# A change to a kernel

A Trainium2 kernel in raw Bass. Each change is traced through the code before it is run; then its result is given, and at the end why.

## The inputs

From the reference program:

~~~python
kernel_name = 'mk_decoder_postln_d2_seqx_r4_9e74df'
~~~

The reference program's inputs, by name, type and shape:

~~~text
x: float32 [2, 1024, 256]
ctx_1024: float32 [2, 154, 256]
mask_Bx1xS2_ik0: int32 [2, 1, 154]
L0_attn_basis_q: float32 [32, 256]
L0_attn_phase_q: float32 [256, 32]
L0_attn_amp_q: float32 [256, 32]
L0_attn_basis_k: float32 [32, 256]
L0_attn_phase_k: float32 [256, 32]
L0_attn_amp_k: float32 [256, 32]
L0_attn_basis_v: float32 [32, 256]
L0_attn_phase_v: float32 [256, 32]
L0_attn_amp_v: float32 [256, 32]
L0_attn_basis_o: float32 [32, 256]
L0_attn_phase_o: float32 [256, 32]
L0_attn_amp_o: float32 [256, 32]
L0_xattn_Wq: float32 [256, 256]
L0_xattn_Wk: float32 [256, 256]
L0_xattn_Wv: float32 [256, 256]
L0_xattn_Wo: float32 [256, 256]
L0_ffn_w1_w: float32 [1024, 256]
L0_ffn_w1_s: float32 [1024]
L0_ffn_w2_w: float32 [1024, 256]
L0_ffn_w2_s: float32 [1024]
L0_ffn_h1_w: float32 [1024, 1024]
L0_ffn_h1_s: float32 [1024]
L0_ffn_h2_w: float32 [1024, 1024]
L0_ffn_h2_s: float32 [1024]
L0_ffn_w3_w: float32 [256, 1024]
L0_ffn_w3_s: float32 [256]
L1_attn_Wk: float32 [256, 256]
L1_attn_bk: float32 [256]
L1_attn_Wv: float32 [256, 256]
L1_attn_bv: float32 [256]
L1_attn_Wq: float32 [256, 256]
L1_attn_bq: float32 [256]
L1_attn_Wkp: float32 [256, 256]
L1_attn_bkp: float32 [256]
L1_attn_Wqp: float32 [256, 256]
L1_attn_bqp: float32 [256]
L1_attn_phase_scale: float32 [256]
L1_attn_ln_g: float32 [256]
L1_attn_ln_b: float32 [256]
L1_attn_Wo: float32 [256, 256]
L1_attn_bo: float32 [256]
L1_xattn_Wq: float32 [256, 256]
L1_xattn_bq: float32 [256]
L1_xattn_Wk: float32 [256, 256]
L1_xattn_bk: float32 [256]
L1_xattn_Wv: float32 [256, 256]
L1_xattn_bv: float32 [256]
L1_xattn_Wo: float32 [256, 256]
L1_xattn_bo: float32 [256]
L1_ffn_index_b: int32 [512]
L1_ffn_index_t: int32 [512]
L1_ffn_sw1: float32 [128, 256]
L1_ffn_sb1: float32 [128]
L1_ffn_sw2: float32 [128, 256]
L1_ffn_sb2: float32 [128]
L1_ffn_sw3: float32 [256, 128]
L1_ffn_sb3: float32 [256]
L1_ffn_s_ln_g: float32 [128]
L1_ffn_s_ln_b: float32 [128]
L1_ffn_sg_w: float32 [1, 256]
L1_ffn_sg_b: float32 [1]
L1_ffn_eg_w: float32 [8, 256]
L1_ffn_eg_b: float32 [8]
L1_ffn_exp_bias: float32 [8]
L1_ffn_ew1: float32 [8, 128, 256]
L1_ffn_eb1: float32 [8, 128]
L1_ffn_ew2: float32 [8, 128, 256]
L1_ffn_eb2: float32 [8, 128]
L1_ffn_ew3: float32 [8, 256, 128]
L1_ffn_eb3: float32 [8, 256]
L1_ffn_sel_ln_g: float32 [128]
L1_ffn_sel_ln_b: float32 [128]
~~~

## The kernel

This version passes the check below. Parts that the changes do not touch are left out, as marked.

~~~python
from contextlib import ExitStack
import numpy as np
import concourse.bass as bass
from concourse import mybir
ALU = mybir.AluOpType
ACT = mybir.ActivationFunctionType
AX_X = mybir.AxisListType.X
F32 = mybir.dt.float32
F32R = mybir.dt.float32r
BF16 = mybir.dt.bfloat16
I32 = mybir.dt.int32
U32 = mybir.dt.uint32
P = 128
B = 2
S = 1024
D = 256
SK = 154
TOK = B * S
TILES = TOK // P
TPB = S // P
HEADS = 16
DH = D // HEADS
SLOTS = B * HEADS
CH = 512
CHUNKS = TOK // CH
HARM = 32
# ... lines 27 to 29 left out
MT = NMOE // P
# ... lines 31 to 33 left out
SCAN = 64
PROD = 6 * DH
# ... lines 36 to 41 stand in the diff
TWO_PI = 2.0 * np.pi
C1 = 6.28125
C2 = float((np.float32(TWO_PI - C1).view(np.uint32) & np.uint32(0xFFFFF000)).view(np.float32))
C3 = float(np.float32(TWO_PI - C1 - C2))
# ... lines 46 to 54 left out
def makers(nc, st, stage):
    def semaphore(name):
        USED.append(nc.alloc_semaphore(f"{stage}_{name}"))
        return USED[-1]
    return (semaphore,
            lambda name, shape, dt: st.enter_context(nc.sbuf_tensor(f"{stage}_{name}", shape, dt)),
            lambda name, shape, dt: st.enter_context(nc.psum_tensor(f"{stage}_{name}", shape, dt)))
# ... lines 62 to 66 left out
        eng.wait_ge(sem, count[0])
    return link
# ... lines 69 to 92 stand in the diff
            pool.wait_ge(zeroed, 1)
            pool.affine_select(out=G.ident[:], in_=G.ident[:], compare_op=ALU.not_equal, fill=1.0, base=0,
                               pattern=[[-1, P]], channel_multiplier=1).then_inc(zeroed, 1)
            pool.memset(G.halfpi[:], float(np.pi / 2)).then_inc(zeroed, 1)
            pool.wait_ge(zeroed, 3)
NB = 4
# ... lines 99 to 113 stand in the diff
            act.wait_ge(stored[j % NB], 16 * len(job.stores) * (j // NB))
        c = job.cols
        for out in (full[:, j % NB, 0:c], parts[:, j % NB, 0, 0:c]):
            act.activation(out, ps[:, j % NB, 0:c], ACT.Identity, bias=job.bias if job.bias is not None else 0.0,
                           scale=job.scale).then_inc(read, 1)
        act.wait_ge(read, 3 * j + 2)
        act.sem_inc(read, 1)
def split_rest(dve, jobs, full, parts, read, rest, split):
    for j, job in enumerate(jobs):
        c = job.cols
        f, p1, p2, p3 = full[:, j % NB, 0:c], *(parts[:, j % NB, n, 0:c] for n in range(3))
        dve.wait_ge(read, 3 * j + 3)
# ... lines 126 to 129 left out
        dve.tensor_tensor(p3, f, p2, ALU.subtract).then_inc(split, 1)
def split_store(sp, jobs, parts, split, stored):
    for j, job in enumerate(jobs):
        sp.wait_ge(split, j + 1)
        for a, b, dst in job.stores:
            sp.dma_start(dst, parts[:, j % NB, :, a:b]).then_inc(stored[j % NB], 16)
    for r in range(NB):
        sp.wait_ge(stored[r], 16 * sum(len(j.stores) for j in jobs[r::NB]))
def parts_view(dram, b, blk, a, n):
    return dram[:, b, blk * P:(blk + 1) * P, a:a + n].rearrange("t p c -> p t c")
def stage_project_self(nc, G):
    with ExitStack() as st:
        sem, sb, psum = makers(nc, st, "ps")
        resT = sb("resT", [96, TOK], F32)
        full = sb("split_full", [P, NB, CH], F32)
        parts = sb("split_parts", [P, NB, 3, CH], BF16)
        tmp = sb("cos_tmp", [96, 2, D], F32)
        ps = psum("ps_split", [P, NB, CH], F32)
        ps_res = psum("ps_res", [P, 2, CH], F32)
        ps_v = psum("ps_v", [P, 2, CH], F32)
        res_made, res_read, w_made, w_step, cos_done = sem("res_made"), sem("res_read"), sem("w_made"), sem("w_step"), sem("cos")
        made, read, rest, split = sem("made"), sem("read"), sem("rest"), sem("split")
# ... lines 152 to 159 stand in the diff
                                    None, [(0, CH, parts_view(dram, c // 2, blk, (c % 2) * CH, CH))]))
# ... lines 161 to 176 stand in the diff
                pe.matmul(ps_v[:, t % 2, 0:D], resT[64:96, t * P:(t + 1) * P], G.holo[64:96, 0, 0, :],
                          start=True, stop=True).then_inc(v_made, 1)
# ... lines 179 to 184 stand in the diff
                link(dve.tensor_scalar(k, k, ROUND, None, ALU.add))
                link(dve.tensor_scalar(k, k, -ROUND, None, ALU.add))
                for cst in (C1, C2, C3):
                    link(dve.scalar_tensor_tensor(ph, k, -cst, ph, ALU.mult, ALU.add))
                link(dve.tensor_scalar(ph, ph, float(np.pi / 2), PI_IN, ALU.add, ALU.min))
                link(dve.tensor_scalar(ph, ph, -PI_IN, None, ALU.max))
            dve.wait_ge(cos_done, 2)
            link(dve.tensor_tensor(G.holo[0:HARM, 0, 1, :], G.holo[0:HARM, 0, 1, :], G.holo[0:HARM, 1, 1, :], ALU.mult))
            dve.tensor_tensor(G.holo[0:96, 0, 0, :], G.holo[0:96, 0, 0, :], G.holo[0:96, 1, 0, :],
                              ALU.mult).then_inc(w_made, 1)
# ... lines 195 to 207 stand in the diff
                act.activation(G.V[:, b * HEADS:(b + 1) * HEADS, tau, :],
                               ps_v[:, t % 2, 0:D].rearrange("p (h d) -> p h d", d=DH), ACT.Copy).then_inc(v_read, 1)
# ... lines 210 to 215 stand in the diff
        full = sb("split_full", [P, NB, CH], F32)
        parts = sb("split_parts", [P, NB, 3, CH], BF16)
        qb = sb("q_bias", [P, 2], F32)
        ps = psum("ps_split", [P, NB, CH], F32)
        ps_v = psum("ps_v", [P, 2, CH], F32)
        made, read, rest, split = sem("made"), sem("read"), sem("rest"), sem("split")
        stored = [sem(f"stored{r}") for r in range(NB)]
        v_made, v_read, qb_made = sem("v_made"), sem("v_read"), sem("qb_made")
        jobs = []
        for blk in range(2):
# ... lines 226 to 249 left out
        def _(dve):
            if bq is not None:
                dve.tensor_scalar(qb[:], G.fvec[:, bq, :], scale, None, ALU.mult).then_inc(qb_made, 1)
            split_rest(dve, jobs, full, parts, read, rest, split)
            for j, (b, kt, a, n) in enumerate(vt):
                dve.wait_ge(v_made, j + 1)
                out = G.Vx[0:n, b * HEADS:(b + 1) * HEADS, kt, :]
                src = ps_v[0:n, j % 2, 0:D].rearrange("p (h d) -> p h d", d=DH)
                if bv_row is None:
                    dve.tensor_copy(out, src).then_inc(v_read, 1)
# ... lines 260 to 285 left out
def run_slots(eng, first, last, loop_from, loop_last, emit, u=4):
    for s in range(first, loop_from):
        emit(Slot(0, s, u))
    turns = (loop_last - loop_from + 1) // u
# ... lines 290 to 292 left out
    for s in range(loop_from + u * turns, last + 1):
        emit(Slot(0, s, u))
RUNS = [(0, 3 * DH, slice(0, 3), 0), (3 * DH, 2 * DH, slice(0, 2), 1), (5 * DH, DH, slice(0, 1), 2)]
LOADS = len(RUNS)
def load_queries(sp, n, stack, dram, ready):
    src = dram.rearrange("t b (h d) c -> t (b h) d c", d=DH)
    for row, rows, qp, kp in RUNS:
        sp.dma_start(stack[row:row + rows], src[qp, n.times(1)]).then_inc(ready, 16)
def load_keys(sp, n, stack, dram, ready):
    src = dram.rearrange("t b (h d) c -> t (b h) d c", d=DH)
# ... lines 303 to 316 stand in the diff
        q_stack = sb("q_stack", [P, 4, S], BF16)
        k_stack = sb("k_stack", [P, 4, S], BF16)
# ... lines 319 to 325 left out
        pscore = psum("ps_score", [P, 2, CH], F32)
        po = psum("ps_out", [P, CH], F32)
        pmisc = psum("ps_misc", [P, CH], F32)
        ready = [sem(f"stack{r}") for r in range(4)]
        rows_in = [sem(f"rows{r}") for r in range(4)]
        const, rows_set = sem("const"), sem("rows_set")
# ... lines 332 to 343 left out
        def _(sp):
            def rows(n):
# ... lines 346 to 352 stand in the diff
                    rows(s + 1)
                if s.c + 4 < SLOTS or not s.known():
                    sp.wait_ge(pv_done, s.times(NKT, NKT))
                    load(s + 4)
            def load(n):
                r = n.ring()
                load_queries(sp, n, q_stack[:, r, :], G.q_dram, ready[r])
# ... lines 360 to 366 stand in the diff
        def _(pool):
            link = linker(pool, const)
            link(pool.memset(values[:], 0.0))
            link(pool.memset(values[:, :, :, DH:DH + 1], 1.0))
            def copy_values(n):
                if not n.known() or n.c >= 4:
                    pool.wait_ge(pv_done, n.times(NKT, -3 * NKT))
                pool.tensor_copy(values[:, n.ring(), :, 0:DH], G.V[:, n.times(1), :, :]).then_inc(values_in, 1)
            run_slots(pool, 0, SLOTS - 1, 4, SLOTS - 1, copy_values)
        @block.tensor
        def _(pe):
            def max_unit(n, m):
                r = n.ring()
                if m == 0:
                    pe.wait_ge(ready[r], n.turn(32 * LOADS, 32 * LOADS))
                wait(pe, max_done, pos(n, (NKT, m - 1)))
                for h in range(2):
                    mm = pe.matmul(pm[:, m % 2, h * CH:(h + 1) * CH], q_stack[0:PROD, r, m * P:(m + 1) * P],
                                   k_stack[0:PROD, r, h * CH:(h + 1) * CH], start=True, stop=True)
                mm.then_inc(max_made, 1)
# ... lines 387 to 391 left out
            def score(s, t, h):
                r = s.ring()
                g = 2 * t + h
# ... lines 395 to 401 stand in the diff
                    pe.wait_ge(values_in, s.times(1, 1))
                    wait(pe, out_read, pos(s, (1, 0)))
# ... lines 404 to 415 left out
            def slot(s):
                known = s.known()
                first = known and s.c == 0
                for t in range(NKT):
                    score(s, t, 0)
# ... lines 421 to 436 stand in the diff
            max_turn(Slot(0, 0), None)
            run_slots(pe, 0, SLOTS - 1, 1, SLOTS - 4, slot)
# ... lines 439 to 441 left out
        def _(act):
            def slot(s):
                for t in range(NKT):
                    e = (s.c * NKT + t) % EB
                    for h in range(2):
# ... lines 447 to 449 left out
                        act.activation(probs[:, e, h * CH:(h + 1) * CH], pscore[:, h, :],
# ... lines 451 to 455 left out
                act.activation(out_raw[:, s.ring(2), :], po[:, 0:2 * P], ACT.Copy).then_inc(out_read, 1)
            run_slots(act, 0, SLOTS - 1, 1, SLOTS - 4, slot)
# ... lines 458 to 467 stand in the diff
                                  negate=True).then_inc(max_done, 1)
            def max_row(n, index):
# ... lines 470 to 477 left out
            def normalise(s, index):
# ... lines 479 to 481 left out
                dve.reciprocal(inv_sum[:, par], sums[:, :, :, DH:DH + 1]).then_inc(recip, 1)
                dve.wait_ge(recip, s.times(1, 1))
                dst = G.A[:, :, head_cols(s)].rearrange("p (j h) d -> p h j d", h=2)
# ... lines 485 to 502 left out
def stage_attention_cross(nc, G, tag):
    ktiles = [(0, P), (P, SK - P)]
    NKT = len(ktiles)
    RING = 8
    UNITS = 4
    QPU = TPB // UNITS
    with ExitStack() as st:
        sem, sb, psum = makers(nc, st, tag)
        q_stack = sb("q_stack", [P, RING, S], BF16)
        k_stack = sb("k_stack", [P, SLOTS, SK], BF16)
# ... lines 513 to 518 left out
        mask_f, mask_i, mask_b = sb("mask_f", [1, B, SK], F32), sb("mask_i", [1, B, SK], I32), sb("mask_b", [1, B, SK], BF16)
        pm = psum("ps_max", [P, 2, CH], F32)
        pscore = psum("ps_score", [P, NKT, 2 * CH], F32)
        po = psum("ps_out", [P, CH], F32)
# ... lines 523 to 529 stand in the diff
        score_made, exp_done, pv_done = sem("score"), sem("exp"), sem("pv")
        out_read, values_in = sem("out_read"), sem("values_in")
        block = st.enter_context(nc.Block())
        def run(eng, first, last, loop_from, loop_last, emit):
            run_slots(eng, first, last, loop_from, loop_last, emit, RING)
# ... lines 535 to 537 left out
        def _(sp):
            def load(n):
                load_queries(sp, n, q_stack[:, n.ring(RING), :], G.qx_dram, ready[n.ring(RING)])
            def rows(n):
                r = n.ring(RING)
                sp.wait_ge(row_done, n.times(1, 1))
                for part in range(2):
                    sp.dma_start(q_stack[MAXROW + part:MAXROW + part + 1, r, :],
                                 max_rows[:, r, part, :]).then_inc(rows_in[r], 16)
            def slot(s):
                if not s.known() or s.c + RING < SLOTS:
                    sp.wait_ge(score_made, s.times(NKT, NKT))
                    load(s + RING)
                if not s.known() or s.c + 3 < SLOTS:
# ... lines 552 to 566 stand in the diff
                load(slot0(n))
            run(sp, 0, SLOTS - 1, 0, SLOTS - RING - 1, slot)
# ... lines 569 to 574 stand in the diff
                link(pool.memset(values[0:m, :, kt, DH:DH + 1], 1.0))
            def copy_values(n):
                if not n.known() or n.c >= 4:
                    pool.wait_ge(pv_done, n.times(1, -3))
                for kt, (a, m) in enumerate(ktiles):
                    pool.tensor_copy(values[0:m, n.ring(), kt:kt + 1, 0:DH],
# ... lines 581 to 583 left out
        def _(pe):
            def max_unit(n, m):
                r = n.ring(RING)
                if m == 0:
                    pe.wait_ge(ready[r], n.turn(16 * LOADS, 16 * LOADS, RING))
                if not n.known() or n.c > 0 or m >= 2:
                    pe.wait_ge(max_done, n.times(UNITS, m - 1))
                for q in range(QPU):
                    t = m * QPU + q
                    mm = pe.matmul(pm[:, m % 2, q * SK:(q + 1) * SK], q_stack[0:PROD + 1, r, t * P:(t + 1) * P],
                                   k_stack[0:PROD + 1, n.times(1), :], start=True, stop=True)
                mm.then_inc(max_made, 1)
# ... lines 596 to 632 left out
            def slot(s):
# ... lines 634 to 639 left out
                if more:
                    max_unit(s + 4, 1)
# ... lines 642 to 645 left out
                scores(s, 1)
                if more:
# ... lines 648 to 660 stand in the diff
            out_turn(slot0(SLOTS - 1))
        @block.scalar
        def _(act):
            def slot(s):
                for t, (a, m) in enumerate(ktiles):
# ... lines 666 to 668 left out
                    act.activation(probs[0:m, (s.c * NKT + t) % 4, :], pscore[0:m, t, :], ACT.Exp).then_inc(exp_done, 1)
# ... lines 670 to 674 left out
            act.wait_ge(const, 2)
            run(act, 0, SLOTS - 1, 2, SLOTS - 1, slot)
# ... lines 677 to 684 stand in the diff
            dve.tensor_scalar(mask_b[:], mask_f[:], 0.0, -1e30, ALU.is_equal, ALU.mult).then_inc(mask_step, 1)
            def max_unit(n, m):
                dve.wait_ge(max_made, n.times(UNITS, m + 1))
                src = pm[:, m % 2, 0:QPU * SK].rearrange("p (q c) -> p q c", q=QPU)
                dve.tensor_reduce(neg_max[:, n.ring(RING), m * QPU:(m + 1) * QPU], src, AX_X, ALU.max,
                                  negate=True).then_inc(max_done, 1)
# ... lines 691 to 699 left out
            def normalise(s):
# ... lines 701 to 703 left out
                dve.reciprocal(inv_sum[:, par], sums[:, :, :, DH:DH + 1]).then_inc(recip, 1)
                dve.wait_ge(recip, s.times(1, 1))
                dst = G.A[:, :, head_cols(s)].rearrange("p (j h) d -> p h j d", h=2)
# ... lines 707 to 730 left out
def stage_attention_over_queries(nc, G):
    ktiles = [(0, P), (P, SK - P)]
    NKT = 2
    EB = 8
    with ExitStack() as st:
        sem, sb, psum = makers(nc, st, "x0")
        q_stack = sb("q_stack", [P, 4, S], BF16)
        k_stack = sb("k_stack", [P, SLOTS, SK], BF16)
# ... lines 739 to 744 left out
        inv_sum = sb("inv_sum", [P, 2, 2, 4], F32)
        pscore = psum("ps_score", [P, 2, 2 * CH], F32)
# ... lines 747 to 753 stand in the diff
        block = st.enter_context(nc.Block())
        @block.sync
        def _(sp):
            def slot(s):
                sp.wait_ge(score_made, s.times(NKT, NKT))
                load(s + 4)
# ... lines 760 to 766 stand in the diff
        @block.gpsimd
        def _(pool):
            link = linker(pool, const)
            link(pool.memset(values[:], 0.0))
            link(pool.memset(probs[:, 1:EB:2, :], 0.0))
            def scale_values(n):
                r = n.ring()
                for kt, (a, m) in enumerate(ktiles):
                    pool.wait_ge(inv_done, n.times(NKT, kt + 1))
                    pool.tensor_tensor(values[0:m, r, kt, 0:DH], G.Vx[0:m, n.times(1), kt, :],
                                       inv_row[0:m, r, kt:kt + 1].broadcast_to([m, DH]), ALU.mult).then_inc(values_in, 1)
                    pool.tensor_copy(values[0:m, r, kt, DH:DH + 1], inv_row[0:m, r, kt:kt + 1]).then_inc(values_in, 1)
            run_slots(pool, 0, SLOTS - 1, 0, SLOTS - 1, scale_values)
        @block.tensor
        def _(pe):
            def scores(s):
                r = s.ring()
                pe.wait_ge(ready[r], s.turn(16 * LOADS, 16 * LOADS))
# ... lines 785 to 808 left out
            def slot(s):
                scores(s)
# ... lines 811 to 821 stand in the diff
                turn(Slot(0, SLOTS - n - 1))
            turn(Slot(0, SLOTS - 1))
        @block.scalar
        def _(act):
            def slot(s):
                for t, (a, m) in enumerate(ktiles):
# ... lines 828 to 830 left out
                    act.activation(probs[0:m, (s.c * NKT + t) % EB, :], pscore[0:m, t, :], ACT.Exp,
                                   bias=neg_max[0:m, s.ring(), t:t + 1],
# ... lines 833 to 838 left out
            act.wait_ge(const, 2)
# ... lines 840 to 843 left out
        def _(dve):
# ... lines 845 to 853 left out
            def normalise(s):
# ... lines 855 to 857 left out
                dve.reciprocal(inv_sum[:, par], sums[:, :, :, DH:DH + 1]).then_inc(recip, 1)
                dve.wait_ge(recip, s.times(1, 1))
                dst = G.A[:, :, head_cols(s)].rearrange("p (j h) d -> p h j d", h=2)
# ... lines 861 to 883 left out
def stage_finish(nc, G, tag, source, operands, row=None, scratch=None):
    memory, resonance = source == "memory", source == "resonance"
    with ExitStack() as st:
        sem, sb, psum = makers(nc, st, tag)
# ... lines 888 to 900 left out
        back_made, back_read, stored = sem("back_made"), sem("back_read"), sem("stored")
# ... lines 902 to 910 left out
        def _(pe):
            def turn(c):
                for n in range(2):
                    if c >= 1:
                        pe.wait_ge(turn_read, 2 * c - 1 + n)
                    for q in range(4):
                        if memory:
                            t, k = 4 * c + 2 * n + q // 2, q % 2
                            src = G.AT[:, k, tile(t)]
                        else:
                            t = 4 * c + q
                            b, tau = t // TPB, t % TPB
                            src = G.A[:, tau, b * D + n * P:b * D + (n + 1) * P]
                        mm = pe.transpose(ps_t[:, n, q * P:(q + 1) * P], src, G.ident[:])
                    mm.then_inc(turned, 1)
            def resonances(c):
                pe.wait_ge(turn_read, 2 * c + 2)
                if c >= 1:
                    pe.wait_ge(ro_read, c)
                for k in range(2):
                    mm = pe.matmul(ps_ro[:], G.basis[:, k, 96:128], G.AT[:, k, c * CH:(c + 1) * CH],
                                   start=(k == 0), stop=(k == 1))
                mm.then_inc(ro_made, 1)
# ... lines 934 to 1072 left out
        sem, sb, psum = makers(nc, st, tag)
        ps = psum("ps_turn", [P, 4, CH], F32)
        turned, read = sem("turned"), sem("read")
# ... lines 1076 to 1090 left out
UNITS_A, UNITS_BC, UNITS_D = 4, 8, 4
UNITS = UNITS_A + 2 * UNITS_BC + UNITS_D
RW = 3
MB = HID // P
def stage_ffn0(nc, G):
    with ExitStack() as st:
        sem, sb, psum = makers(nc, st, "f0")
# ... lines 1098 to 1101 left out
        full = sb("h_full", [P, 2, CH], F32)
# ... lines 1103 to 1110 left out
        made, gate_done, full_done, hi_done, lo_done = sem("made"), sem("gate"), sem("full"), sem("hi"), sem("lo")
# ... lines 1112 to 1218 left out
        def _(act):
# ... lines 1220 to 1235 left out
            def chunk(c, last, first=False):
# ... lines 1237 to 1246 left out
                for layer in range(2):
                    for m in range(MB):
# ... lines 1249 to 1256 left out
                        act.activation(h_hi[:, 1 - layer, m, :], pp[:, m % 4, :], ACT.Gelu,
                                       scale=G.ffn_s[:, 2 + layer, m:m + 1]).then_inc(hi_done, 1)
# ... lines 1259 to 1280 left out
        def _(dve):
# ... lines 1282 to 1316 left out
            def chunk(c, last, first=False):
# ... lines 1318 to 1322 left out
                for u in range(UNITS_A):
                    for m in (2 * u, 2 * u + 1):
                        dve.wait_ge(made, c * MADE + (2 * m + 2))
# ... lines 1326 to 1358 left out
def stage_holographic(nc, G):
    with ExitStack() as st:
        sem, sb, psum = makers(nc, st, "lo")
        kq = sb("key_query", [P, 2, 2, CH], F32)
# ... lines 1363 to 1369 stand in the diff
        ps = psum("ps_lo", [P, 8, CH], F32)
        const, made, read = sem("const"), sem("made"), sem("read")
        step, reduced, trig, magnitude = sem("step"), sem("reduced"), sem("trig"), sem("magnitude")
        doubled = sem("doubled")
        rev = sb("per_revolution", [P, 2], F32)
        bound_done, scanned, mixed, filed = sem("bound"), sem("scanned"), sem("mixed"), sem("filed")
        block = st.enter_context(nc.Block())
        TILES_C = 10
        ORDER = [(which, blk) for which in range(3) for blk in range(2)] + [(3, 0), (4, 0), (3, 1), (4, 1)]
        units = [(c, blk) for c in range(CHUNKS) for blk in range(2)]
        @block.gpsimd
        def _(pool):
            pool.memset(keep[:], 1.0).then_inc(const, 1)
            pool.wait_ge(const, 1)
            pool.memset(keep[:].rearrange("p (g t) -> p g t", t=SCAN)[:, :, 0:1], 0.0).then_inc(const, 1)
            pool.tensor_scalar(vb[:], G.fvec[:, V_LBV, :], 1.0 / 16, None, ALU.mult).then_inc(const, 1)
            def bind(n):
# ... lines 1387 to 1398 stand in the diff
            for n in range(len(units)):
                bind(n)
# ... lines 1401 to 1404 left out
        def _(pe):
            n = 0
            for c in range(CHUNKS):
                for which, blk in ORDER:
                    mat = (M_LK, M_LQ, M_LV, M_LKP, M_LQP)[which]
                    if n >= 8:
                        pe.wait_ge(read, n - 7)
                    if which >= 3:
                        pe.wait_ge(read, c * TILES_C + (2 if which == 3 else 4))
                    for k in range(2):
                        rhs = kq[:, which - 3, k, :] if which >= 3 else G.xT[:, k, c * CH:(c + 1) * CH]
                        mm = pe.matmul(ps[:, n % 8, :], G.wmat[:, mat, k, blk * P:(blk + 1) * P], rhs,
                                       start=(k == 0), stop=(k == 1))
                    mm.then_inc(made, 1)
                    n += 1
        @block.scalar
        def _(act):
# ... lines 1422 to 1433 stand in the diff
                for which, blk in ORDER:
                    vec = (V_LBK, V_LBQ, V_LBV, V_LBKP, V_LBQP)[which]
                    if c >= 1 and (which, blk) in ((2, 0), (3, 0)):
                        trigonometry(2 * c - 2 if which == 2 else 2 * c - 1)
                    act.wait_ge(made, n + 1)
                    src = ps[:, n % 8, :]
                    if which < 2:
                        act.activation(kq[:, which, blk, :], src, ACT.Identity,
                                       bias=G.fvec[:, vec, blk:blk + 1]).then_inc(read, 1)
                    elif which == 2:
                        if c >= 2:
                            act.wait_ge(bound_done, 4 * (c - 1))
                        act.activation(val[:, c % 2, blk, :], src, ACT.Identity, bias=vb[:, blk:blk + 1],
                                       scale=1.0 / 16).then_inc(read, 1)
                    else:
                        if c >= 2:
                            act.wait_ge(reduced, 2 * (c - 1))
                        act.activation(th[:, c % 2, which - 3, blk, :], src, ACT.Tanh,
                                       bias=G.fvec[:, vec, blk:blk + 1]).then_inc(read, 1)
# ... lines 1453 to 1456 left out
        def _(dve):
            link = linker(dve, step)
            def reduce_phase(n):
                c, blk = units[n]
                dve.wait_ge(read, (c + 1) * TILES_C - 2 * (1 - blk))
                if n >= 2:
                    dve.wait_ge(trig, 2 * n - 2)
# ... lines 1464 to 1477 left out
            def file(n):
                c, blk = units[n]
                dve.wait_ge(mixed, 2 * n + 2)
# ... lines 1481 to 1483 left out
            dve.wait_ge(const, 3)
# ... lines 1485 to 1492 left out
def stage_gather(nc, I, G):
    with ExitStack() as st:
        sem, sb, psum = makers(nc, st, "ga")
# ... lines 1496 to 1499 left out
        same = sb("same", [P, MT, NMOE], F32)
        dup = sb("dup", [P, MT], F32)
        col_in, row_in, gathered = sem("col_in"), sem("row_in"), sem("gathered")
        step, same_done, kept, turned, read = sem("step"), sem("same"), sem("kept"), sem("turned"), sem("read")
        tok_done = sem("tok")
        G.small_in, G.expert_in, G.shared_in = sem("small_in"), sem("expert_in"), sem("shared_in")
        ps = psum("ps_ga", [P, 2, CH], F32)
        block = st.enter_context(nc.Block())
        @block.sync
        def _(sp):
            for n, name in enumerate(("index_b", "index_t")):
                with nc.allow_non_contiguous_dma(reason="512 indices"):
                    sp.dma_start(col_i[:, n, :], I[name].rearrange("(q p) -> p q", p=P)).then_inc(col_in, 16)
            for n, name in enumerate(("index_b", "index_t")):
# ... lines 1514 to 1519 stand in the diff
            sp.dma_start(G.sw3[:], I["sw3"]).then_inc(G.shared_in, 16)
            sp.dma_start(G.ew3[:], I["ew3"]).then_inc(G.shared_in, 16)
        @block.vector
        def _(dve):
# ... lines 1524 to 1526 left out
            link(dve.scalar_tensor_tensor(G.tok_f[:], col_f[:, 0, :], float(S), col_f[:, 1, :], ALU.mult, ALU.add))
# ... lines 1528 to 1538 left out
        def _(pool):
            pool.wait_ge(tok_done, 1)
            for q in range(MT):
                pool.indirect_dma_start(G.X[:, TILES + q, :], None, G.x_dram.rearrange("t p d -> (t p) d"),
                                        bass.IndirectOffsetOnAxis(ap=G.tok[:, q:q + 1], axis=0)).then_inc(gathered, 16)
# ... lines 1544 to 1548 left out
        def _(pe):
            pe.wait_ge(gathered, 16 * MT)
# ... lines 1551 to 1555 left out
        def _(act):
            for blk in range(2):
                act.wait_ge(turned, blk + 1)
                act.activation(G.xT[:, blk, TOK:TOK + NMOE], ps[:, blk, :], ACT.Copy).then_inc(read, 1)
def stage_gates(nc, G):
    with ExitStack() as st:
        sem, sb, psum = makers(nc, st, "sh")
# ... lines 1563 to 1570 left out
        ps = psum("ps_sh", [P, 4, CH], F32)
        pg = psum("ps_g", [P, CH], F32)
        pt = psum("ps_t", [P, CH], F32)
        made, biased, silu, z_done = sem("made"), sem("biased"), sem("silu"), sem("z")
# ... lines 1575 to 1579 left out
        def _(pe):
# ... lines 1581 to 1586 left out
            for t in range(XT):
# ... lines 1588 to 1592 left out
                mm.then_inc(made, 1)
# ... lines 1594 to 1611 left out
        def _(act):
            act.wait_ge(logit_done, 1)
            act.activation(scores[:], logits[:], ACT.Sigmoid).then_inc(score_done, 1)
            for t in range(XT):
                act.wait_ge(biased, t + 1)
                act.activation(G.Z[:, t, :], h[:, t % 4, 0:EH], ACT.Silu).then_inc(silu, 1)
                if t == XT - 5:
                    act.wait_ge(hotT_made, 1)
                    for dst in (G.hotT, G.hotT_b):
                        act.activation(dst[:], pt[0:NEXP, :], ACT.Copy).then_inc(hotT_read, 1)
# ... lines 1622 to 1667 left out
def stage_mixture(nc, G, out):
    with ExitStack() as st:
        sem, sb, psum = makers(nc, st, "mx")
# ... lines 1671 to 1678 left out
        ph = psum("ps_h", [P, MT, CH], F32)
# ... lines 1680 to 1688 left out
        stored, scattered = sem("stored"), sem("scattered")
        block = st.enter_context(nc.Block())
        ZG = XT // 4
# ... lines 1692 to 1889 left out
        sb = lambda *a: st.enter_context(nc.sbuf_tensor(*a))
        self.X = sb("X", [P, XT, D], F32)
        self.xT = sb("xT", [P, 2, TOK + NMOE], F32)
        self.ident = sb("ident", [P, P], F32)
        self.halfpi = sb("halfpi", [P, 1], F32)
# ... lines 1895 to 1899 left out
        dram = lambda name, shape, dt: nc.dram_tensor(name, shape, dt).ap()
        self.q_dram = dram("q_parts", [3, B, D, S], BF16)
        self.k_dram = dram("k_parts", [3, B, D, S], BF16)
        self.qx_dram = dram("qx_parts", [3, B, D, S], BF16)
        self.kx_dram = dram("kx_parts", [3, B, D, SK], BF16)
# ... lines 1905 to 1907 left out
        G = Shared(nc, st)
        G.ffn_units, G.ffn_w3, G.mask = I["ffn_units"], I["ffn_w3"], I["mask"]
# ... lines 1910 to 1914 left out
            G.basis, G.holo = sb("basis", [P, 2, P], F32), sb("holo", [96, 2, 2, D], F32)
# ... lines 1916 to 1930 left out
        sb = lambda *a: st.enter_context(nc.sbuf_tensor(*a))
        G.A, G.AT = sb("A_l1", [P, TPB, B * D], F32), sb("AT_l1", [P, 2, TOK], F32)
# ... lines 1933 to 1942 left out
        sb = lambda *a: st.enter_context(nc.sbuf_tensor(*a))
        G.ew12, G.ew3 = sb("ew12", [P, 2, NEXP, D], F32), sb("ew3", [P, NEXP, D], F32)
        G.sw12, G.sw3 = sb("sw12", [P, 2, D], F32), sb("sw3", [P, D], F32)
        G.gw, G.eb = sb("gw", [P, 2, 9], F32), sb("eb", [NEXP, 2 * D], F32)
        G.Z, G.ZT = sb("Z", [P, XT, EH], F32), sb("ZT", [P, 1, TOK + NMOE], F32)
        G.shared_g, G.pair = sb("shared_g", [P, MT, D], F32), sb("pair", [P, MT, 2], F32)
        G.hotT, G.hotT_b = sb("hotT", [NEXP, NMOE], F32), sb("hotT_b", [NEXP, NMOE], BF16)
        G.pick = sb("pick", [NEXP, NEXP, P], BF16)
# ... lines 1951 to 1955 left out
        loaded = st.enter_context(nc.semaphore("ctx_loaded"))
# ... lines 1957 to 2011 left out
    I = {k: nc.dram_tensor("in_" + k, v.shape, _mybir.dt.from_np(v.dtype), kind="ExternalInput").ap()
         for k, v in arrays.items()}
# ... lines 2014 to 2017 left out
~~~

## The check

Each version is built for the chip and then run in the instruction-level simulator with its race detector on. The run must end, and the outputs must be finite and agree with the reference within bounds. A version can fail by a data race, a semaphore race, a deadlock, NaN or inf, wrong values, a read of memory that it has not written, or a refusal by the build. The simulator fills memory that was never written with NaN and refuses most reads of bytes that still belong to an earlier tile.

## Change 1, to the kernel above

~~~diff
--- before.py
+++ after.py
@@ -36,6 +36,7 @@
 MASKROW = PROD
 MAXROW = PROD + 1
 KROWS = PROD + 3
+ONES = float(np.uint32(0x3F803F80).view(np.float32))
 VW = 32
 RSQRT_MAGIC = float(0x5F3759DF)
 ROUND = 12582912.0
@@ -69,24 +70,27 @@
 def stage_setup(nc, I, G):
     with ExitStack() as st:
         sem, sb, psum = makers(nc, st, "setup")
-        loaded, zeroed = sem("loaded"), sem("zeroed")
+        zeroed = sem("zeroed")
+        G.basis_in, G.holo_in, G.rest_in = sem("basis_in"), sem("holo_in"), sem("rest_in")
+        G.x_in = [sem(f"x_in{c}") for c in range(CHUNKS)]
         block = st.enter_context(nc.Block())
         @block.sync
         def _(sp):
-            loads = [
-                (G.xT[:, :, 0:TOK], I["x_fm"].rearrange("k p t -> p k t")),
-                (G.basis[:], I["basis"].rearrange("k p h -> p k h")),
-                (G.holo[0:96, 0, 0, :], I["phase_qkv"]), (G.holo[0:96, 1, 0, :], I["amp_qkv"]),
-                (G.holo[0:HARM, 0, 1, :], I["phase_o"]), (G.holo[0:HARM, 1, 1, :], I["amp_o"]),
+            sp.dma_start(G.basis[:], I["basis"].rearrange("k p h -> p k h")).then_inc(G.basis_in, 16)
+            for dst, src in ((G.holo[0:96, 0, 0, :], I["phase_qkv"]), (G.holo[0:HARM, 0, 1, :], I["phase_o"]),
+                             (G.holo[0:96, 1, 0, :], I["amp_qkv"]), (G.holo[0:HARM, 1, 1, :], I["amp_o"])):
+                sp.dma_start(dst, src).then_inc(G.holo_in, 16)
+            for c in range(CHUNKS):
+                sp.dma_start(G.xT[:, :, c * CH:(c + 1) * CH],
+                             I["x_fm"][:, :, c * CH:(c + 1) * CH].rearrange("k p t -> p k t")).then_inc(G.x_in[c], 16)
+            for dst, src in (
                 (G.X[:, 0:TILES, :], I["x_tm"].rearrange("t p d -> p t d")),
                 (G.ctxT[:], I["ctx_fm"].rearrange("k p t -> p k t")),
                 (G.wmat[:], I["wmat"]), (G.fvec[:], I["fvec"]), (G.ffn_s[:], I["ffn_s"]),
                 (G.evec[:], I["evec"]), (G.grow[:], I["grow"].rearrange("(o r) -> o r", o=1).broadcast_to([P, 17])),
                 (G.rvec[:], I["rvec"].rearrange("(o r) d -> o r d", o=1).broadcast_to([P, NROWS, D])),
-            ]
-            for dst, src in loads:
-                sp.dma_start(dst, src).then_inc(loaded, 16)
-            sp.wait_ge(loaded, 16 * len(loads))
+            ):
+                sp.dma_start(dst, src).then_inc(G.rest_in, 16)
         @block.gpsimd
         def _(pool):
             pool.memset(G.ident[:], 0.0).then_inc(zeroed, 1)
@@ -99,15 +103,15 @@
 class Job:
     def __init__(self, products, cols, scale, bias, stores):
         self.products, self.cols, self.scale, self.bias, self.stores = products, cols, scale, bias, stores
-def split_products(pe, jobs, ps, made, read):
-    for j, job in enumerate(jobs):
+def split_products(pe, jobs, ps, made, read, first=0, last=None):
+    for j, job in list(enumerate(jobs))[first:last]:
         if j >= NB:
             pe.wait_ge(read, 3 * (j - NB + 1))
         for n, (lhsT, rhs) in enumerate(job.products):
             mm = pe.matmul(ps[:, j % NB, 0:job.cols], lhsT, rhs, start=(n == 0), stop=(n == len(job.products) - 1))
         mm.then_inc(made, 1)
-def split_read(act, jobs, ps, full, parts, made, read, split, stored):
-    for j, job in enumerate(jobs):
+def split_read(act, jobs, ps, full, parts, made, read, split, stored, first=0, last=None):
+    for j, job in list(enumerate(jobs))[first:last]:
         act.wait_ge(made, j + 1)
         if j >= NB:
             act.wait_ge(split, j - NB + 1)
@@ -152,8 +156,8 @@
         stored = [sem(f"stored{r}") for r in range(NB)]
         v_made, v_read = sem("v_made"), sem("v_read")
         jobs = []
-        for which, dram, scale in ((0, G.q_dram, DH ** -0.5), (1, G.k_dram, 1.0)):
-            for c in range(CHUNKS):
+        for c in range(CHUNKS):
+            for which, dram, scale in ((0, G.q_dram, DH ** -0.5), (1, G.k_dram, 1.0)):
                 for blk in range(2):
                     r = slice(HARM * which, HARM * which + HARM)
                     jobs.append(Job([(G.holo[r, 0, 0, blk * P:(blk + 1) * P], resT[r, c * CH:(c + 1) * CH])], CH, scale,
@@ -161,16 +165,23 @@
         block = st.enter_context(nc.Block())
         @block.tensor
         def _(pe):
-            for c in range(CHUNKS):
+            def resonances(c):
+                pe.wait_ge(G.x_in[c], 16)
                 if c >= 2:
                     pe.wait_ge(res_read, c - 1)
                 for k in range(2):
                     mm = pe.matmul(ps_res[0:96, c % 2, :], G.basis[:, k, 0:96], G.xT[:, k, c * CH:(c + 1) * CH],
                                    start=(k == 0), stop=(k == 1))
                 mm.then_inc(res_made, 1)
+            pe.wait_ge(G.basis_in, 16)
+            resonances(0)
+            resonances(1)
             pe.wait_ge(w_made, 1)
-            pe.wait_ge(res_read, CHUNKS)
-            split_products(pe, jobs, ps, made, read)
+            for c in range(CHUNKS):
+                pe.wait_ge(res_read, c + 1)
+                split_products(pe, jobs, ps, made, read, 4 * c, 4 * c + 4)
+                if c + 2 < CHUNKS:
+                    resonances(c + 2)
             for t in range(TILES):
                 if t >= 2:
                     pe.wait_ge(v_read, t - 1)
@@ -179,6 +190,7 @@
         @block.vector
         def _(dve):
             link = linker(dve, w_step)
+            dve.wait_ge(G.holo_in, 64)
             for rows, o in ((96, 0), (HARM, 1)):
                 ph, k = G.holo[0:rows, 0, o, :], tmp[0:rows, o, :]
                 link(dve.tensor_scalar(k, ph, 1.0 / TWO_PI, 0.25, ALU.mult, ALU.add))
@@ -195,13 +207,18 @@
             split_rest(dve, jobs, full, parts, read, rest, split)
         @block.scalar
         def _(act):
-            for c in range(CHUNKS):
+            def resonances(c):
                 act.wait_ge(res_made, c + 1)
                 act.activation(resT[:, c * CH:(c + 1) * CH], ps_res[0:96, c % 2, :], ACT.Copy).then_inc(res_read, 1)
             act.wait_ge(w_step, 16)
             act.activation(G.holo[0:96, 0, 0, :], G.holo[0:96, 0, 0, :], ACT.Sin).then_inc(cos_done, 1)
             act.activation(G.holo[0:HARM, 0, 1, :], G.holo[0:HARM, 0, 1, :], ACT.Sin).then_inc(cos_done, 1)
-            split_read(act, jobs, ps, full, parts, made, read, split, stored)
+            resonances(0)
+            resonances(1)
+            for c in range(CHUNKS):
+                split_read(act, jobs, ps, full, parts, made, read, split, stored, 4 * c, 4 * c + 4)
+                if c + 2 < CHUNKS:
+                    resonances(c + 2)
             for t in range(TILES):
                 act.wait_ge(v_made, t + 1)
                 b, tau = t // TPB, t % TPB
@@ -210,6 +227,7 @@
         @block.sync
         def _(sp):
             split_store(sp, jobs, parts, split, stored)
+            sp.wait_ge(G.rest_in, 16 * 8)
 def stage_project_cross(nc, G, tag, mq, mk, mv, scale, bq, bk, bv_row):
     with ExitStack() as st:
         sem, sb, psum = makers(nc, st, tag)
@@ -303,14 +321,15 @@
     for row, rows, qp, kp in RUNS:
         one = src[kp:kp + 1, n.times(1)]
         sp.dma_start(stack[row:row + rows], one.broadcast_to([rows // DH, DH, one.shape[-1]])).then_inc(ready, 16)
-def load_all_keys(sp, stack, dram, ready):
-    src = dram.rearrange("t b (h d) c -> t d (b h) c", d=DH)
+def load_batch_keys(sp, b, stack, dram, ready):
+    src = dram.rearrange("t b (h d) c -> t b d h c", d=DH)
     for row, rows, qp, kp in RUNS:
         for r in range(row, row + rows, DH):
-            sp.dma_start(stack[r:r + DH], src[kp]).then_inc(ready, 16)
+            sp.dma_start(stack[r:r + DH, b * HEADS:(b + 1) * HEADS, :], src[kp, b]).then_inc(ready, 16)
 def stage_attention(nc, G, tag):
     NKT = S // P
     EB = 4
+    ROWS = PROD + 2
     STEP_O, STEP_M = 2, 4
     with ExitStack() as st:
         sem, sb, psum = makers(nc, st, tag)
@@ -346,7 +365,7 @@
                 r = n.ring()
                 sp.wait_ge(row_done, n.times(1, 1))
                 for part in range(2):
-                    sp.dma_start(q_stack[MAXROW + part:MAXROW + part + 1, r, :],
+                    sp.dma_start(q_stack[PROD + part:PROD + part + 1, r, :],
                                  max_rows[:, r, part, :]).then_inc(rows_in[r], 16)
             def slot(s):
                 if s.c + 1 < SLOTS or not s.known():
@@ -360,7 +379,7 @@
                 load_keys(sp, n, k_stack[:, r, :], G.k_dram, ready[r])
             for n in range(4):
                 load(Slot(0, n))
-            sp.wait_ge(rows_set, 3)
+            sp.wait_ge(rows_set, 1)
             rows(Slot(0, 0))
             run_slots(sp, 0, SLOTS - 1, 0, SLOTS - 5, slot)
         @block.gpsimd
@@ -395,7 +414,7 @@
                 if g == 0:
                     pe.wait_ge(rows_in[r], s.turn(32, 32))
                 wait(pe, exp_done, pos(s, (2 * NKT, g - 1)))
-                pe.matmul(pscore[:, h, :], k_stack[0:KROWS, r, t * P:(t + 1) * P], q_stack[0:KROWS, r, h * CH:(h + 1) * CH],
+                pe.matmul(pscore[:, h, :], k_stack[0:ROWS, r, t * P:(t + 1) * P], q_stack[0:ROWS, r, h * CH:(h + 1) * CH],
                           start=True, stop=True).then_inc(score_made, 1)
             def pv(s, t):
                 if t == 0:
@@ -421,16 +440,16 @@
                     score(s, t, 1)
                     if t == 0 and not first:
                         pv(s + -1, NKT - 1)
+                    if not known or s.c + 2 < SLOTS:
+                        max_unit(s + 2, t)
                     if t >= 1:
                         pv(s, t - 1)
-                    if not known or s.c + 2 < SLOTS:
-                        max_unit(s + 2, t)
                     if t == STEP_O and not first:
                         out_turn(s + -1, s.times(2, 0))
                     if t == STEP_M and (not known or s.c + 1 < SLOTS):
                         max_turn(s + 1, s.times(2, 1))
             pe.wait_ge(const, 2)
-            pe.wait_ge(rows_set, 3)
+            pe.wait_ge(rows_set, 1)
             for n in range(2):
                 for m in range(NKT):
                     max_unit(Slot(0, n), m)
@@ -458,10 +477,7 @@
             read_out(Slot(0, SLOTS - 1))
         @block.vector
         def _(dve):
-            dve.memset(k_stack[PROD:KROWS, :, :], 1.0).then_inc(rows_set, 1)
-            dve.memset(q_stack[PROD:KROWS, :, :], 1.0).then_inc(rows_set, 1)
-            dve.wait_ge(rows_set, 1)
-            dve.memset(k_stack[MASKROW:MASKROW + 1, :, :], 0.0).then_inc(rows_set, 1)
+            dve.memset(k_stack[PROD:ROWS, :, :].bitcast(F32), ONES).then_inc(rows_set, 1)
             def max_unit(n, m):
                 dve.wait_ge(max_made, n.times(NKT, m + 1))
                 dve.tensor_reduce(neg_max[:, n.ring(), m:m + 1], pm[:, m % 2, :], AX_X, ALU.max,
@@ -523,7 +539,8 @@
         pmisc = psum("ps_misc", [P, CH], F32)
         ready = [sem(f"stack{r}") for r in range(RING)]
         rows_in = [sem(f"rows{r}") for r in range(RING)]
-        const, rows_one, mask_in, mask_step, keys_in = sem("const"), sem("rows_one"), sem("mask_in"), sem("mask_step"), sem("keys_in")
+        const, rows_one, query_one, mask_in, mask_step = sem("const"), sem("rows_one"), sem("query_one"), sem("mask_in"), sem("mask_step")
+        batch_in = [sem(f"keys{b}") for b in range(B)]
         max_made, max_done = sem("max_made"), sem("max_done")
         max_turned, row_hi, row_done, row_free = sem("max_turned"), sem("row_hi"), sem("row_done"), sem("row_free")
         out_turned, recip, filed = sem("out_turned"), sem("recip"), sem("filed")
@@ -552,15 +569,16 @@
                     rows(s + 3)
             sp.dma_start(mask_i[:], G.mask.rearrange("(o b) s -> o b s", o=1)).then_inc(mask_in, 16)
             load(slot0(0))
-            load_all_keys(sp, k_stack, G.kx_dram, keys_in)
+            for b in range(B):
+                load_batch_keys(sp, b, k_stack, G.kx_dram, batch_in[b])
             sp.wait_ge(rows_one, 1)
             sp.wait_ge(mask_step, 2)
             for b in range(B):
                 sp.dma_start(k_stack[MASKROW:MASKROW + 1, b * HEADS:(b + 1) * HEADS, :],
-                             mask_b[:, b:b + 1, :].broadcast_to([1, HEADS, SK])).then_inc(keys_in, 16)
+                             mask_b[:, b:b + 1, :].broadcast_to([1, HEADS, SK])).then_inc(batch_in[b], 16)
             for n in range(1, 4):
                 load(slot0(n))
-            sp.wait_ge(rows_one, 2)
+            sp.wait_ge(query_one, 2)
             for n in range(4, RING):
                 if n < 7:
                     rows(slot0(n - 4))
@@ -569,6 +587,8 @@
         @block.gpsimd
         def _(pool):
             link = linker(pool, const)
+            for h in range(2):
+                pool.memset(q_stack[PROD:KROWS, h * 4:(h + 1) * 4, :].bitcast(F32), ONES).then_inc(query_one, 1)
             link(pool.memset(values[:], 0.0))
             link(pool.memset(probs[:, 1:4:2, :], 0.0))
             for kt, (a, m) in enumerate(ktiles):
@@ -648,13 +668,16 @@
                     max_unit(s + 4, 2)
                     max_unit(s + 4, 3)
             pe.wait_ge(const, 4)
-            pe.wait_ge(rows_one, 2)
-            pe.wait_ge(keys_in, 16 * 8)
+            pe.wait_ge(rows_one, 1)
+            pe.wait_ge(query_one, 1)
+            pe.wait_ge(batch_in[0], 16 * 7)
             for n in range(4):
                 for m in range(UNITS):
                     max_unit(slot0(n), m)
                 if n < 3:
                     max_turn(slot0(n), None)
+            pe.wait_ge(query_one, 2)
+            pe.wait_ge(batch_in[1], 16 * 7)
             run(pe, 0, SLOTS - 1, 3, SLOTS - 5, slot)
             products(slot0(SLOTS - 1))
             out_turn(slot0(SLOTS - 2))
@@ -677,8 +700,7 @@
             read_out(slot0(SLOTS - 1))
         @block.vector
         def _(dve):
-            dve.memset(k_stack[PROD:KROWS, :, :], 1.0).then_inc(rows_one, 1)
-            dve.memset(q_stack[PROD:KROWS, :, :], 1.0).then_inc(rows_one, 1)
+            dve.memset(k_stack[PROD:KROWS, :, :].bitcast(F32), ONES).then_inc(rows_one, 1)
             dve.wait_ge(mask_in, 16)
             dve.tensor_copy(mask_f[:], mask_i[:]).then_inc(mask_step, 1)
             dve.wait_ge(mask_step, 1)
@@ -747,7 +769,7 @@
         po = psum("ps_out", [P, CH], F32)
         pt = psum("ps_turn", [P, CH], F32)
         ready = [sem(f"stack{r}") for r in range(4)]
-        const, keys_in = sem("const"), sem("keys_in")
+        const, batch_in = sem("const"), [sem(f"keys{b}") for b in range(B)]
         score_made, max_done, exp_done, inv_done = sem("score"), sem("max"), sem("exp"), sem("inv")
         values_in, pv_done, out_read, turned, recip, filed = (sem("values_in"), sem("pv"), sem("out_read"),
                                                               sem("turned"), sem("recip"), sem("filed"))
@@ -760,7 +782,8 @@
             def load(n):
                 load_queries(sp, n, q_stack[:, n.ring(), :], G.qx_dram, ready[n.ring()])
             load(Slot(0, 0))
-            load_all_keys(sp, k_stack, G.kx_dram, keys_in)
+            for b in range(B):
+                load_batch_keys(sp, b, k_stack, G.kx_dram, batch_in[b])
             for n in range(1, 4):
                 load(Slot(0, n))
             run_slots(sp, 0, SLOTS - 5, 0, SLOTS - 5, slot)
@@ -811,11 +834,12 @@
                 products(s + -2)
                 turn(s + -3)
             pe.wait_ge(const, 2)
-            pe.wait_ge(keys_in, 96)
+            pe.wait_ge(batch_in[0], 96)
             scores(Slot(0, 0))
             scores(Slot(0, 1))
             scores(Slot(0, 2))
             products(Slot(0, 0))
+            pe.wait_ge(batch_in[1], 96)
             run_slots(pe, 3, SLOTS - 1, 4, SLOTS - 1, slot)
             for n in (2, 1):
                 products(Slot(0, SLOTS - n))
@@ -1363,7 +1387,7 @@
         val = sb("value", [P, 2, 2, CH], F32)
         th = sb("tanh", [P, 2, 2, 2, CH], F32)
         ph, turns = sb("phase", [P, 2, 2, CH], F32), sb("turns", [P, 2, 2, CH], F32)
-        sn, cs = sb("sine", [P, 2, 2, CH], F32), sb("cosine", [P, 2, 2, CH], F32)
+        sn, cs = sb("sine", [P, 3, 2, CH], F32), sb("cosine", [P, 3, 2, CH], F32)
         bound, mem = sb("bound", [P, 2, 2, CH], F32), sb("memory", [P, 2, 2, CH], F32)
         keep = sb("keep", [P, CH], F32)
         vb = sb("value_bias", [P, 2], F32)
@@ -1387,12 +1411,12 @@
                 c, blk = units[n]
                 pool.wait_ge(trig, 2 * n + 2)
                 for part, src in enumerate((cs, sn)):
-                    pool.tensor_tensor(bound[:, n % 2, part, :], val[:, c % 2, blk, :], src[:, n % 2, 0, :],
+                    pool.tensor_tensor(bound[:, n % 2, part, :], val[:, c % 2, blk, :], src[:, n % 3, 0, :],
                                        ALU.mult).then_inc(bound_done, 1)
             def retrieve(n):
                 pool.wait_ge(scanned, 2 * n + 2)
                 for part, src in enumerate((cs, sn)):
-                    pool.tensor_tensor(mem[:, n % 2, part, :], mem[:, n % 2, part, :], src[:, n % 2, 1, :],
+                    pool.tensor_tensor(mem[:, n % 2, part, :], mem[:, n % 2, part, :], src[:, n % 3, 1, :],
                                        ALU.mult).then_inc(mixed, 1)
             for t in range(TILES):
                 pool.tensor_scalar(G.X[:, t, :], G.X[:, t, :], 2.0, None, ALU.mult).then_inc(doubled, 1)
@@ -1422,12 +1446,12 @@
             act.wait_ge(const, 3)
             def trigonometry(n):
                 act.wait_ge(reduced, n + 1)
-                if n >= 2:
-                    act.wait_ge(mixed, 2 * n - 2)
+                if n >= 3:
+                    act.wait_ge(mixed, 2 * n - 4)
                 act.activation(turns[:, n % 2], ph[:, n % 2], ACT.Abs).then_inc(magnitude, 1)
-                act.activation(sn[:, n % 2], ph[:, n % 2], ACT.Sin).then_inc(trig, 1)
+                act.activation(sn[:, n % 3], ph[:, n % 2], ACT.Sin).then_inc(trig, 1)
                 act.wait_ge(magnitude, n + 1)
-                act.activation(cs[:, n % 2], turns[:, n % 2], ACT.Sin, bias=G.halfpi[:, 0:1],
+                act.activation(cs[:, n % 3], turns[:, n % 2], ACT.Sin, bias=G.halfpi[:, 0:1],
                                scale=-1.0).then_inc(trig, 1)
             n = 0
             for c in range(CHUNKS):
@@ -1514,6 +1538,7 @@
                 sp.dma_start(row_i[:, n, :], I[name].rearrange("(o m) -> o m", o=1).broadcast_to([P, NMOE])).then_inc(row_in, 16)
             sp.dma_start(G.gw[:], I["gw"].rearrange("k p c -> p k c")).then_inc(G.small_in, 16)
             sp.dma_start(G.sw12[:], I["sw12"].rearrange("k p c -> p k c")).then_inc(G.small_in, 16)
+            sp.wait_ge(gathered, 16 * MT)
             for k in range(2):
                 sp.dma_start(G.ew12[:, k], I["ew12"][k]).then_inc(G.expert_in, 16)
             sp.dma_start(G.eb[:], I["eb"]).then_inc(G.expert_in, 16)
~~~

### Trace

1. The hunks, in order.
- `ONES`: an fp32 constant with bits 0x3F803F80.
- `stage_setup`: `loaded` and its final wait go; `basis_in`, `holo_in`, `x_in[c]`, `rest_in` come.
- `split_products`, `split_read`: take a job range.
- `stage_project_self`: jobs reordered by chunk; PE and ACT interleave `resonances` with jobs; DVE waits on `holo_in`; SP waits on `rest_in`.
- `load_batch_keys` replaces `load_all_keys`.
- `stage_attention`: `ROWS = PROD + 2`, max rows at `PROD + part`, `rows_set` 3 to 1, `max_unit` before `pv`, one memset.
- `stage_attention_cross`: `batch_in`, `query_one`, the `q_stack` memset moves to Pool.
- `stage_attention_over_queries`: `batch_in`.
- `stage_holographic`: `sn`, `cs` get three slots.
- `stage_gather`: SP waits on `gathered`.

2. Setup counts. One basis DMA gives 16; PE has `pe.wait_ge(G.basis_in, 16)`. Four holo DMAs give 64; DVE has `dve.wait_ge(G.holo_in, 64)`. Each `x_in[c]` has one DMA and a wait for 16. The rest list is X, ctxT, wmat, fvec, ffn_s, evec, grow, rvec: 8 DMAs, matching `16 * 8`. The DMA page of the Trainium skill, "DMA: Bandwidth & Descriptors", states that only the full count means all data landed; every wait here is for the full count.

3. Does `stage_project_self` read anything before it lands? It reads `G.basis`, `G.xT`, `G.holo`; the job bias is `None`. ACT touches `G.holo` after `act.wait_ge(w_step, 16)`, which follows the DVE wait on `holo_in`. PE reads `G.holo` after `w_made`. The eight rest tensors are first used in later stages, behind `sp.wait_ge(G.rest_in, 16 * 8)` at the end of this block. The new `basis_in`, `holo_in`, `x_in[c]` and `rest_in` semaphores are allocated through `nc.alloc_semaphore` into `USED`, not on the stage's ExitStack; the lines that free or clear `USED` are left out. `G.small_in` in `stage_gather` is declared in the same cross-stage form, which shows that `USED` outlives a stage somewhere, though the unseen line decides it.

4. Interleave, CHUNKS = 4, 16 jobs, job j = 4c + 2·which + blk. PE: res 0, res 1 (`res_made` 2), wait `w_made`. ACT: wait `w_step` 16 (8 links × 2), two Sin, `cos_done` 2; DVE then raises `w_made`. None of this needs PE, so no cycle. ACT copies res 0, 1 (`res_read` 2). c = 0: PE waits `res_read` ≥ 1, jobs 0–3, then res 2 waits `res_read` ≥ 1 before rewriting `ps_res[:, 0]`, read by copy 0. c = 1: `res_read` ≥ 2, job 4 waits `read` ≥ 3, given by ACT's job 0; res 3 waits `res_read` ≥ 2 for slot 1. c = 2: `res_read` ≥ 3 comes from ACT's res 2, issued after jobs 0–3, needing `res_made` 3, already issued. c = 3: `res_read` ≥ 4 from ACT's res 3 after jobs 4–7. Each job reads `resT[r, c*CH:(c+1)*CH]` of its own chunk, and the V matmuls follow `res_read` ≥ 4. The order resolves.

5. The `stored` counts: every job has one store, and j % NB is still the slot, so `16 * (j // NB)` holds; `enumerate` precedes the slice, so j stays global. Each job carries its own `parts_view(dram, c // 2, blk, ...)`. `ps`, `ps_res`, `ps_v` use 4 + 2 + 2 separate banks.

6. `ONES` legality. 0x3F80 is bf16 1.0, so each fp32 word holds two ones. `k_stack[96:98, :, :]` rows are 4 × 1024 bf16; in the cross stage 32 × 154 bf16, with 154 even, 77 words, slot step 308 bytes, a multiple of 4. The value is about 1.0019, a normal fp32 that survives the Python float exactly. Start partition 96 is a quadrant start. On Pool, `q_stack[96:99, h*4:(h+1)*4, :]` is SBUF, and the two memsets cover disjoint slots.

7. Self attention rows. PROD = 96, ROWS = 98. The score matmul reads `q_stack[0:98]`: rows 0–95 from `load_queries`, rows 96, 97 from `rows`, which now writes `PROD + part`, behind `pe.wait_ge(rows_in[r], s.turn(32, 32))`. `k_stack[96:98]` holds ones behind `pe.wait_ge(rows_set, 1)`. The dropped row contributed 0 × 1. `max_unit` reads `0:PROD` only. With the `q_stack` memset gone, are rows 96–97 read unwritten? No: the wait at g == 0 precedes each slot's first score. `rows_set` reaches 1 by its one increment, provided lines left out hold no other wait on it.

8. `max_unit(s + 2, t)` before `pv(s, t - 1)`. It waits `max_done` for unit m − 2 and, at m = 0, `ready`. DVE's `max_unit` needs `max_made` only, but the DVE order against `normalise` and `max_row` is left out. At t = 0 the order is unchanged, since `pv(s, t - 1)` is skipped. At t ≥ 1 the wait concerns the unit issued two steps earlier. `normalise` depends on `out_turn`, which keeps its place after both calls, so moving one `pv` later adds no cycle through the printed lines.

9. Cross attention keys. `load_batch_keys` issues 3 + 2 + 1 = 6 DMAs per batch; the old count 16 × 8 was 6 + 2 masks; now 6 + 1 = 7 per batch, matching `16 * 7`. Source `src[kp, b]` is [16, 16, 154], as is the destination slice. The prologue's `max_unit` for n = 0–3 reads `k_stack[0:97, n]`, batch 0, behind `batch_in[0]`, and `q_stack` slots 0–3 row 96. Slot s reads keys up to s + 4, after `batch_in[1]`. The mask DMA over row 96 follows `sp.wait_ge(rows_one, 1)`.

10. Is `pe.wait_ge(query_one, 1)` met by the wrong memset? Both increments come from Pool, h = 0 first. The "GPSIMD Engine Reference" of the Trainium skill calls completion a join over eight cores, each taking its instructions in turn, and warns that consecutive instructions are no barrier between cores. Both memsets write partitions 96–98, all of core 6, so h = 0 finishes first and the value 1 means slots 0–3. Slots 4–7 come after `pe.wait_ge(query_one, 2)`; the `rows` DMAs to rows 97–98 follow `sp.wait_ge(query_one, 2)`. `rows_one` now has one increment and both waits ask for 1.

11. Over queries: 6 DMAs give 96 per batch; scores 0–2 use batch 0; `batch_in[1]` is awaited before slot 3, far ahead of slot 16.

12. Holographic. `trigonometry(n)` writes slot n % 3, last read by `bind(n - 3)` and `retrieve(n - 3)`. `mixed` after `retrieve(n - 3)` is 2(n − 3) + 2 = 2n − 4: n = 3 gives 2, n = 7 gives 10. `bind(n - 3)` precedes, since the scan consumes `bound`. Did the old wait also guard `turns` and `ph`? `turns[n % 2]` is written by Abs after `reduced` ≥ n + 1, and `reduce_phase(n)` waits `trig` ≥ 2n − 2, the end of `trigonometry(n - 2)`; that chain covers both. Growth is 2 × 4 KiB per partition; the stage total cannot be formed from the printed lines.

13. Gather. `gathered` needs `tok_done`, which needs `col_in` (issued before the new SP wait). `16 * MT` is the full count, the same as PE's. The expert loads are only delayed, with no cycle.

14. No fault follows from the printed lines. The riskiest new accesses are the reads of setup data across a block boundary, closed by the `basis_in`, `x_in`, `holo_in` and `rest_in` waits, and the partial wait on `query_one`, closed by step 10. Residual doubts are the unseen handling of `USED`, the unseen DVE order, and 8 KiB more SBUF. The forecast is a pass.

Verdict before the run: it passes the check (chance of passing: 77 in 100).

### Result

The version failed with a data race.

~~~text
RaceCondition: Serialization hazard (Pool instruction with Q7 core 0 writing SBUF partitions 96-111 then Pool instruction with Q7 core 6 writing SBUF partitions 96-111): the earlier instruction is Pool instruction #281 and engine Pool is only synchronized with Pool instructions through #279 when the current instruction issues; two Q7 cores both reading, or both writing, the same 16 SBUF partitions at the same time can corrupt data and hang the Pool engine (seen on trn2 hardware). Make the Pool engine wait for the earlier instruction's completion before it issues the current one.
Earlier instruction:
I-9808 :  PL Memset out=[dt.float32@a4_q_stack_set+395264:[[4096, 3], [1, 2048]]] mode=Const constant=1065369472  update:S[a4_query_one]++1
Current instruction:
I-9809 :  PL Memset out=[dt.float32@a4_values_set:[[256, 128], [1, 256]]] mode=Const constant=0  update:S[a4_const]++1
~~~

## Trying a fix

The message sets the `values` memset, I-9809, against Pool #281, I-9808. Offset 395264 is 96 * 4096 + 2048, so #281 is the `h = 1` memset of `q_stack`. Pool cores are counted from the operand's start partition: partitions 96-98 fall to core 0 there, whereas core 6 serves 96-111 of the 128-partition `values`. Pool is synchronized only through #279, because neither new memset is followed by a wait, and `link` waits only after its own instruction. The added loop set this off; step 10 wrongly put both its memsets on core 6. Pool must wait for `query_one` to reach 2 before `values`. Waiting for `h + 1` inside the loop supplies that and also orders the second increment after the first, which PE's wait for 1 counts. The other hunks add no Pool instruction.

~~~diff
--- before.py
+++ after.py
@@ -590,4 +590,5 @@
             for h in range(2):
                 pool.memset(q_stack[PROD:KROWS, h * 4:(h + 1) * 4, :].bitcast(F32), ONES).then_inc(query_one, 1)
+                pool.wait_ge(query_one, h + 1)
             link(pool.memset(values[:], 0.0))
             link(pool.memset(probs[:, 1:4:2, :], 0.0))
~~~

The second wait completes #281 before the `values` memset issues, so core 0 and core 6 cannot overlap. Each wait asks only for increments Pool has already issued, so it cannot deadlock; the counts 1 and 2 seen by PE and SP stay, as does `const`. No memory is added. The remaining risk is a later fault hidden by this early stop, chiefly in the three-slot `sn` and `cs` or the delayed gather loads, whose printed waits appear sound. Chance of passing: 88 in 100.

The patched version passed the check.

The run confirms that the check passes once Pool waits after each memset; the patched version was not run on a chip. The wait for 2 cures the fault. It gives up the overlap with the `values` memset and keeps the change. The wait for 1 also separates the two `q_stack` memsets. The hazard did not ask for that, and no run tested either wait alone. No other printed Pool hunk needs mending.

## Why change 1 failed

The deciding rule comes from the message: two Q7 cores must not both read, or both write, the same 16 SBUF partitions at once, even in different tensors. Before the change the `q_stack` memset ran on DVE, and the `values` memset opened the printed Pool stream, so no Pool write on another core came just before it in that block. The message reports corruption and hangs seen on trn2; a chip test was not run.

The trace in hindsight. Step 10 went wrong: "Both memsets write partitions 96–98, all of core 6" takes the core from the partition number instead of counting from the operand's start partition. The step quoted the warning that consecutive Pool instructions are no barrier between cores, yet applied it only to the pair of new memsets and to `pe.wait_ge(query_one, 1)`. No step visited the next Pool instruction, `link(pool.memset(values[:], 0.0))`. Step 6's "the two memsets cover disjoint slots" is true, but it does not bear on the Pool instruction that follows them: disjoint bytes do not make Pool writes independent. The printed hunk showed the sign: the neighbouring Pool memsets are wrapped in `link`, while the new ones are followed by no Pool wait and start at another partition than the follower. Step 14's "No fault follows from the printed lines" is therefore false.

To carry over. When a Pool compute instruction is added, check it against the Pool instructions before and after it that no wait separates from it, and count the cores of each operand from that operand's start partition. If two different cores would both read, or both write, the same 16 SBUF partitions, even in different tensors, Pool must wait for the earlier instruction's completion before it issues the later one.
